# A change to a kernel

A Trainium2 kernel in raw Bass. Each change is traced through the code before it is run; then its result is given, and at the end why.

## The inputs

From the reference program:

~~~python
kernel_name = 'mk_pixart_seq_d4_seqx_r4_bf41e4'
~~~

The reference program's inputs, by name, type and shape:

~~~text
x: float32 [4, 512, 256]
cond_1024: float32 [4, 256]
ctx_1024: float32 [4, 64, 256]
mask_BxS2_bf0: bool [4, 64]
L0_xcond_w_ada: float32 [256, 2304]
L0_xcond_b_ada: float32 [2304]
L0_xcond_w_qkv: float32 [256, 768]
L0_xcond_b_qkv: float32 [768]
L0_xcond_w_so: float32 [256, 256]
L0_xcond_b_so: float32 [256]
L0_xcond_w_q: float32 [256, 256]
L0_xcond_b_q: float32 [256]
L0_xcond_w_kv: float32 [256, 512]
L0_xcond_b_kv: float32 [512]
L0_xcond_w_co: float32 [256, 256]
L0_xcond_b_co: float32 [256]
L0_xcond_w_m1: float32 [256, 2048]
L0_xcond_b_m1: float32 [2048]
L0_xcond_w_m2: float32 [1024, 256]
L0_xcond_b_m2: float32 [256]
L1_xcond_W_mod: float32 [256, 1536]
L1_xcond_b_mod: float32 [1536]
L1_xcond_W_qkv: float32 [256, 768]
L1_xcond_b_qkv: float32 [768]
L1_xcond_W_proj: float32 [256, 256]
L1_xcond_b_proj: float32 [256]
L1_xcond_W_qc: float32 [256, 256]
L1_xcond_b_qc: float32 [256]
L1_xcond_W_kvc: float32 [256, 512]
L1_xcond_b_kvc: float32 [512]
L1_xcond_W_cproj: float32 [256, 256]
L1_xcond_b_cproj: float32 [256]
L1_xcond_W_mlp1: float32 [256, 1024]
L1_xcond_b_mlp1: float32 [1024]
L1_xcond_W_mlp2: float32 [1024, 256]
L1_xcond_b_mlp2: float32 [256]
L2_xcond_ada_w: float32 [256, 1536]
L2_xcond_ada_b: float32 [1536]
L2_xcond_qkv_w: float32 [256, 768]
L2_xcond_qkv_b: float32 [768]
L2_xcond_sa_proj_w: float32 [256, 256]
L2_xcond_sa_proj_b: float32 [256]
L2_xcond_q_w: float32 [256, 256]
L2_xcond_q_b: float32 [256]
L2_xcond_kv_w: float32 [256, 512]
L2_xcond_kv_b: float32 [512]
L2_xcond_ca_proj_w: float32 [256, 256]
L2_xcond_ca_proj_b: float32 [256]
L2_xcond_fc1_w: float32 [256, 1024]
L2_xcond_fc1_b: float32 [1024]
L2_xcond_fc2_w: float32 [1024, 256]
L2_xcond_fc2_b: float32 [256]
L3_xcond_ln_gamma: float32 [256]
L3_xcond_ln_beta: float32 [256]
L3_xcond_Wq: float32 [256, 256]
L3_xcond_Wk: float32 [256, 256]
L3_xcond_Wv: float32 [256, 256]
L3_xcond_router_W: float32 [768, 3]
L3_xcond_router_b: float32 [3]
L3_xcond_e_w1: float32 [3, 768, 512]
L3_xcond_e_b1: float32 [3, 512]
L3_xcond_e_w2: float32 [3, 512, 256]
L3_xcond_e_b2: float32 [3, 256]
L3_xcond_gate_w1: float32 [768, 256]
L3_xcond_gate_b1: float32 [256]
L3_xcond_gate_w2: float32 [256, 256]
L3_xcond_gate_b2: float32 [256]
L3_xcond_out_w: float32 [256, 256]
L3_xcond_out_b: float32 [256]
~~~

## The kernel

This version passes the check below. Parts that the changes do not touch are left out, as marked.

~~~python
from contextlib import ExitStack
import numpy as np
import concourse.bass as bass
from concourse import mybir
F32 = mybir.dt.float32
F32R = mybir.dt.float32r
U8 = mybir.dt.uint8
U32 = mybir.dt.uint32
ALU = mybir.AluOpType
ACT = mybir.ActivationFunctionType
AX = mybir.AxisListType
P = 128
NB, T, C = 4, 512, 256
NT, KC = T // P, C // P
NH, HD = 16, 16
NQ = NH // 4
S2 = 64
SHIFT, TOPK = 64, 16
SCALE = float(HD) ** -0.5
# ... lines 20 to 22 left out
NX = 3
RH = 512
RC = RH // P
# ... lines 26 to 41 left out
ADA = [18, 12, 12]
# ... lines 43 to 47 left out
HIDC = 8
# ... lines 49 to 54 stand in the diff
    def at(self, layer, b, k):
        base = self.first + sum(NB * n for n in self.per[:layer])
        assert base + k > 0
        return b * self.per[layer] + (base + k)
    def end(self, layer):
        return self.first + sum(NB * n for n in self.per[: layer + 1])
def build(nc, a, out):
    with ExitStack() as ctx:
        def sb(name, shape, dt=F32):
            return ctx.enter_context(nc.sbuf_tensor(name, shape, dt))
        def sem(name):
            return ctx.enter_context(nc.semaphore(name))
# ... lines 67 to 75 stand in the diff
        xn = sb("xn", [P, NT, C])
        v_aug = sb("v_aug", [P, NT, NH, 2 * HD])
# ... lines 78 to 83 left out
        zeros = sb("zeros", [P, C])
# ... lines 85 to 88 left out
        cond_s = sb("cond_s", [P, KC, NB])
# ... lines 90 to 97 left out
        mv = sb("mv", [P, NT, 2])
# ... lines 99 to 104 stand in the diff
        mrow_words = sb("mrow_words", [1, NB * S2 // 4], U32)
# ... lines 106 to 115 left out
        bank = ctx.enter_context(nc.psum_tensor("bank", [P, 8, T], F32))
        A, B, O, X = 0, 2, 6, 7
        def place(at, *shape):
            n = int(np.prod(shape))
            v = weights[:, at:at + n]
            if len(shape) == 2:
                v = v.rearrange("p (k n) -> p k n", k=shape[0])
            if len(shape) == 3:
# ... lines 124 to 159 stand in the diff
        xT = work[:, 0:2, :]
        uT = work[:, 2:4, :]
# ... lines 162 to 166 left out
        p_one = sb("p_one", [P, T])
        p_tm = [p_one[:, :], wf[:, 3 * T:4 * T]]
# ... lines 169 to 183 stand in the diff
        consts = sem("consts"); const_r = sem("const_r")
# ... lines 185 to 187 left out
        ada_ps = sem("ada_ps"); ada_ok = sem("ada_ok"); mask_ok = sem("mask_ok")
# ... lines 189 to 194 stand in the diff
        ln_rstd = sig("ln_rstd", *n_ln)
# ... lines 196 to 204 left out
        qk_lo = sig("qk_lo", 4, 4, 4, 0)
        v_ps = sig("v_ps", 2, 2, 2, 0)
        v_ok = sig("v_ok", 2, 2, 2, 0)
        s_ps = sig("s_ps", *(NQ * u for u in UNITS), 0)
        s_max = sig("s_max", *(NQ * u for u in UNITS), 0)
        mT_ps = sig("mT_ps", NQ, NQ, NQ, 0)
        mT_hi = sig("mT_hi", NQ, NQ, NQ, 0)
        mT_lo = sig("mT_lo", NQ, NQ, NQ, 0)
        st_ps = sig("st_ps", *(NQ * 2 * k for k in KCH), 0)
# ... lines 214 to 219 stand in the diff
        ctx2_ok = sig("ctx2_ok", 1, 1, 1, 1)
# ... lines 221 to 248 left out
        def kxn(ap):
# ... lines 250 to 263 stand in the diff
        ROWS = [
            [("bv", a["L0_xcond_b_qkv"][2 * C:]), ("bvx", a["L0_xcond_b_kv"][C:]), ("bco", a["L0_xcond_b_co"]),
             ("bm2", a["L0_xcond_b_m2"])],
            [("bv", a["L1_xcond_b_qkv"][2 * C:]), ("bvx", a["L1_xcond_b_kvc"][C:]), ("bco", a["L1_xcond_b_cproj"]),
             ("bm2", a["L1_xcond_b_mlp2"])],
            [("bv", a["L2_xcond_qkv_b"][2 * C:]), ("bvx", a["L2_xcond_kv_b"][C:]), ("bco", a["L2_xcond_ca_proj_b"]),
# ... lines 270 to 276 stand in the diff
            for name, src in ROWS[L]:
                eng.dma_start(W[L][name], src.partition_broadcast(P)).then_inc(d_w[L], 16)
            if L < 3:
                eng.wait_ge(so_zero, L + 1)
                so = SO[L].rearrange("(q j d) n -> j d q n", j=4, d=HD)
                for j in range(4):
                    eng.dma_start(W[L]["so"][32 * j:32 * j + HD, :, :], so[j]).then_inc(d_w[L], 16)
# ... lines 284 to 292 stand in the diff
        def _(sp):
            for name, (inp, at, n) in VECS.items():
                src = a[inp]
                if len(src.shape) == 2:
# ... lines 297 to 303 stand in the diff
                sp.dma_start(xv[:, 0:NT - 1, :], a["x"][b, FULL, :].rearrange("(t p) c -> p t c", p=P)).then_inc(d_x, 16)
                sp.dma_start(xv[0:SHIFT, NT - 1, :], a["x"][b, T - SHIFT:, :]).then_inc(d_x, 16)
# ... lines 306 to 312 stand in the diff
                with sp.Fori(0, NB) as b:
                    for i in range(4):
                        sp.wait_ge(qk_hi.sem, qk_hi.at(L, b, i + 1))
# ... lines 316 to 349 stand in the diff
                xv = x_all[:, bass.ds(b * (NT * C), NT * C)].rearrange("p (t c) -> p t c", t=NT)
                ob = out[bass.ds(b, 1), :, :].rearrange("o s c -> (o s) c")
                sp.dma_start(ob[FULL, :].rearrange("(t p) c -> p t c", p=P), xv[:, 0:NT - 1, :]).then_inc(d_out, 16)
                sp.dma_start(ob[T - SHIFT:T, :], xv[0:SHIFT, NT - 1, :]).then_inc(d_out, 16)
                sp.dma_start(ob[0:SHIFT, :], xv[SHIFT:P, NT - 1, :]).then_inc(d_out, 16)
            sp.wait_ge(d_out, 16 * 3 * NB)
        @blk.gpsimd
        def _(po):
            n = [0]
            def link(ins):
                n[0] += 1
                ins.then_inc(pool_chain, 1)
                po.wait_ge(pool_chain, n[0])
# ... lines 363 to 382 left out
            link(po.memset(ones_pair[0:S2, 0:HD], 1.0))
# ... lines 384 to 389 stand in the diff
            link(po.tensor_scalar(var_eps[:, 0:2], mv[:, 0:2, 1], EPS[1], None, ALU.add))
            po.tensor_tensor(rstd[:, 0:2], var_eps[:, 0:2], half_neg[:, 0:2], ALU.pow).then_inc(ctx_rstd, 1)
            fresh()
            po.wait_ge(ada_ps, 3)
            po.memset(W[1]["so"], 0.0).then_inc(so_zero, 1)
            for L in range(4):
# ... lines 396 to 400 left out
                with po.Fori(0, NB) as b:
# ... lines 402 to 429 left out
                    else:
# ... lines 431 to 435 left out
                        for g, blk_no in enumerate(GATES[L]):
# ... lines 437 to 442 left out
                            po.wait_ge(bg_ok.sem, bg_ok.at(L, b, j))
                        po.wait_ge(kx_ok.sem, kx_ok.at(L, b, 1))
                        for k in range(KC):
                            i = po.tensor_tensor(k_bd[:, k, :, :], kxT[:, k, :].unsqueeze(1).to_broadcast([P, 8, S2]),
                                                 head_mask[:, :].unsqueeze(2).to_broadcast([P, 8, S2]), ALU.mult)
# ... lines 448 to 453 stand in the diff
                        add_bias(1, 2)
                    fresh()
        @blk.tensor
        def _(pe):
            mm = nc.tensor.matmul
            def wait(s, L, b, k):
                pe.wait_ge(s.sem, s.at(L, b, k))
            def apart():
                pe.sem_inc(apart_pe, 1)
            pe.sem_inc(p_used.sem, 1)
            pe.sem_inc(vx_ps.sem, 1)
            pe.wait_ge(consts, 1)
            pe.wait_ge(d_vecs, 16 * len(VECS))
# ... lines 467 to 476 stand in the diff
            for v in range(2):
# ... lines 478 to 497 left out
            for L in range(3):
                w = W[L]
                pe.wait_ge(d_w[L], 16 * N_LOADS[L])
                with pe.Fori(0, NB) as b:
# ... lines 502 to 529 left out
                    for t in range(NT):
                        for k in range(KC):
                            i = mm(bank[:, A + t // 2, (t % 2) * C:(t % 2 + 1) * C], hT[:, k, t * P:(t + 1) * P], w["qkv"][:, k, 2 * C:3 * C],
# ... lines 533 to 557 stand in the diff
                            wait(mT_lo, L, b, g)
                        else:
                            wait(vx_ok, L, b, 1)
# ... lines 561 to 612 stand in the diff
                    transposes(L, b, 1)
# ... lines 614 to 649 left out
# ... lines 650 to 655 stand in the diff
# ... lines 656 to 670 left out
            for m in range(NX * RC + 2):
                for k in range(KC):
                    e = m // RC
                    lhs = g1_anchor[:, k, (m - NX * RC) * P:(m - NX * RC + 1) * P] if m >= NX * RC else w1_anchor[e][:, k, (m % RC) * P:(m % RC + 1) * P]
# ... lines 675 to 680 left out
            with pe.Fori(0, NB) as b:
# ... lines 682 to 716 left out
                def hidden(m):
# ... lines 718 to 724 stand in the diff
                    wait(act_ok, L, b, RC * (e + 1))
                    for t in range(NT):
# ... lines 727 to 731 left out
                        if t % 2:
# ... lines 733 to 738 stand in the diff
                    i = nc.tensor.transpose(bank[:, X, t * NX:(t + 1) * NX], logT[:, t * P:(t + 1) * P], ident[0:NX, 0:NX])
# ... lines 740 to 759 left out
        def _(ac):
            act = nc.scalar.activation
# ... lines 762 to 767 stand in the diff
            cv = VECS["cond"][1]
            cond_cols = vecs[:, cv:cv + NB * KC].rearrange("p (b k) -> p k b", b=NB)
            act(cond_s[:, :, :], cond_cols, ACT.Silu).then_inc(cond_ok, 1)
# ... lines 771 to 776 left out
            def to_feature(L, b, j):
                for k in range(KC):
# ... lines 779 to 784 left out
                    else:
# ... lines 786 to 788 left out
# ... lines 789 to 800 stand in the diff
                        nc.scalar.copy(gate_rows[:, blk_no, :], bank[:, X, 0:C]).then_inc(gate_ok.sem, 1)
# ... lines 802 to 808 left out
# ... lines 809 to 836 stand in the diff
                        wait(qx_ps, L, b, m + 1)
                        act(qT[:, m, :], bank[:, B + m, :], ACT.Identity, bias=vecs[:, qv + m:qv + m + 1]).then_inc(qx_ok.sem, 1)
# ... lines 839 to 859 left out
                    for m in range(HIDC):
                        at = 2 * m if L == 0 else m
                        wait(up_ps, L, b, at + 1)
                        if m == 0:
                            wait(ox_ps, L, b, 2)
                        act(hid[:, m, :], bank[:, B + at % 4, :], fn, bias=vecs[:, mv_ + m:mv_ + m + 1]).then_inc(act_ok.sem, 1)
# ... lines 866 to 871 stand in the diff
            with ac.Fori(0, NB) as b:
                wait(kx_ps, L, b, 1)
                nc.scalar.copy(kxT[:, :, :], bank[:, X, 0:KC * S2].rearrange("p (k s) -> p k s", k=KC)).then_inc(kx_ok.sem, 1)
# ... lines 875 to 908 left out
        def _(dv):
            n = [0]
            V = nc.vector
            def link(ins):
                n[0] += 1
                ins.then_inc(dve_chain, 1)
                dv.wait_ge(dve_chain, n[0])
# ... lines 916 to 918 left out
            def wait(s, L, b, k):
                dv.wait_ge(s.sem, s.at(L, b, k))
            def apart():
                dv.sem_inc(apart_dve, 1)
            dv.sem_inc(ox_ok.sem, 1)
# ... lines 924 to 931 stand in the diff
            link(V.tensor_scalar(mask_row[0:1, :, :], mrow_words[:, :].bitcast(U8).rearrange("p (b s) -> p b s", b=NB), MASKED, None, ALU.mult))
# ... lines 933 to 982 left out
            for L in range(3):
# ... lines 984 to 986 left out
                with dv.Fori(0, NB) as b:
# ... lines 988 to 998 left out
                    for h in range(2):
                        ps = bank[h * S2:(h + 1) * S2, X, 0:C].rearrange("p (r e d) -> p r e d", e=2, d=HD)[:, :, h, :]
                        bv = w["bvx"].rearrange("p (r e d) -> p r e d", e=2, d=HD)[h * S2:(h + 1) * S2, :, h, :]
# ... lines 1002 to 1011 left out
                    for h in range(2):
                        wait(v_ps, L, b, h + 1)
                        for t in range(2):
                            i = V.tensor_tensor(v_aug[:, 2 * h + t, :, 0:HD],
                                                bank[:, A + h, t * C:(t + 1) * C].rearrange("p (h d) -> p h d", d=HD),
                                                w["bv"].rearrange("p (h d) -> p h d", d=HD), ALU.add)
# ... lines 1018 to 1033 stand in the diff
                            dv.wait_ge(d_mput[s], b * 64 + (L * NB * 64 + 32 * ((g - 1) // 2 + 1)))
# ... lines 1035 to 1049 stand in the diff
                        for t in range(NT):
# ... lines 1051 to 1143 left out
                            V.tensor_scalar(xn[:, t, :], w["b2"][:, 0, :], pr[:, t, 0:1], None, ALU.mult).then_inc(dve_chain, 1)
                        else:
                            V.scalar_tensor_tensor(out=xn[:, t, :], in0=w["b2"][:, e, :], scalar=pr[:, t, e:e + 1], in1=xn[:, t, :],
                                                   op0=ALU.mult, op1=ALU.add).then_inc(dve_chain, 1)
# ... lines 1148 to 1172 left out
                    link(V.tensor_tensor(ps, ps, w["ob"].unsqueeze(1).to_broadcast([P, 2, C]), ALU.add))
# ... lines 1174 to 1195 left out
~~~

## The check

Each version is built for the chip and then run in the instruction-level simulator with its race detector on. The run must end, and the outputs must be finite and agree with the reference within bounds. A version can fail by a data race, a semaphore race, a deadlock, NaN or inf, wrong values, a read of memory that it has not written, or a refusal by the build. The simulator fills memory that was never written with NaN and refuses most reads of bytes that still belong to an earlier tile. The race detector takes semaphore waits and drains, with what follows from them, as order. Queue order serves between TensorE's matmuls and transposes, except in the row-tile case below; on another engine it does not order a compute instruction's write after an earlier compute instruction's read, whatever the distance. It also counts as data races, when nothing orders them, two engines on one PSUM bank and 32-partition quadrant, reads included; two matmuls from different row tiles of one tiling mode into one bank and quadrant; and two Pool instructions in which different Q7 cores both read or both write the same 16 partitions, the cores being counted from each operand's start partition. A wait on an engine's compute instruction covers its earlier compute instructions. Most reads of SBUF or PSUM bytes last written under another tensor's name are refused, padding included.

## Change 1, to the kernel above

~~~diff
--- before.py
+++ after.py
@@ -49,6 +49,22 @@
 UP = [16, 8, 8]
 UNITS = [4, 16, 16]
 KCH = [1, 4, 4]
+EARLY = 1536 + NQ * C + 2 * C + 4 * C + 2 * C + 4 * C
+EARLY1 = EARLY + UP[0] * KC * P + HIDC * C
+WORDS = EARLY1 + EARLY
+SLOTS = 3
+KS = 96
+MAX_ROW = 64
+LEAD = [8, 12, 12]
+OUT_DELAY, LOW_DELAY = 1, [1, 2, 2]
+def tiles_before(L, w):
+    return min(NQ * UNITS[L], UNITS[L] * (w // KCH[L] + 1) + (w % KCH[L]) * UNITS[L] // KCH[L] + LEAD[L])
+def tile_range(L, w):
+    return range(tiles_before(L, w - 1) if w > 0 else 0, tiles_before(L, w))
+def due_after(L, n, delay):
+    return [g for g in range(NQ) if n == min(NQ * UNITS[L] - 1, (g + 1) * UNITS[L] - 1 + delay)]
+def outs_in(L, w):
+    return [g for n in tile_range(L, w) for g in due_after(L, n, OUT_DELAY)]
 class Signal:
     def __init__(self, sem, per, first=0):
         self.sem, self.per, self.first = sem, per, first
@@ -67,9 +83,9 @@
         def sig(name, *per, first=0):
             return Signal(sem(name), per, first)
         x_all = sb("x_all", [P, NB * NT * C])
-        weights = sb("weights", [P, 23826])
-        q_stack = sb("q_stack", [P, 2, 4, T], F32R)
-        k_stack = sb("k_stack", [P, 2, 4, T], F32R)
+        weights = sb("weights", [P, WORDS])
+        q_stack = sb("q_stack", [P, SLOTS, 4, T], F32R)
+        k_stack = sb("k_stack", [P, SLOTS, 4, T], F32R)
         probs = sb("probs", [P, 2, 4, T])
         work = sb("work", [P, 4, T])
         hT = sb("hT", [P, KC, T])
@@ -99,6 +115,7 @@
         var_eps = sb("var_eps", [P, NT])
         rstd = sb("rstd", [P, NT])
         half_neg = sb("half_neg", [P, NT])
+        minus_one = sb("minus_one", [P, 1])
         nm = sb("nm", [P, NT, NH])
         diag = hT[:, 0, 0:KC * P].rearrange("p (k n) -> p k n", k=KC)
         top = sb("top", [P, 8, 2, 8])
@@ -124,36 +141,47 @@
                 v = v.rearrange("p (e k n) -> p e k n", e=shape[0], k=shape[1])
             return v, at + n
         W = [dict() for _ in range(4)]
-        START = [0, 11776, 0, 9728]
-        ends = []
         for L in range(3):
-            at = START[L]
+            at = (0, EARLY1, 0)[L]
             for name, shape in [("qkv", (KC, 3 * C)), ("so", (NQ, C)), ("qx", (KC, C)), ("kvx", (KC, 2 * C)),
-                                ("co", (KC, C)), ("m1", (KC, UP[L] * P)), ("m2", (HIDC, C)),
-                                ("bv", (C,)), ("bvx", (C,)), ("bco", (C,)), ("bm2", (C,))]:
+                                ("co", (KC, C)), ("bv", (C,)), ("bvx", (C,)), ("bco", (C,)), ("bm2", (C,))]:
                 W[L][name], at = place(at, *shape)
-            ends.append(at)
-        at = START[3]
-        for name, shape in [("q", (KC, C)), ("k", (KC, C)), ("v", (KC, C)), ("w1", (NX, 4, RH)), ("w2", (NX, RC, C)),
-                            ("g1", (4, C)), ("g2", (KC, C)), ("o", (KC, C)), ("r", (6, NX)),
-                            ("b2", (NX, C)), ("gb2", (C,)), ("ob", (C,))]:
+            assert at == (0, EARLY1, 0)[L] + EARLY
+            if L == 1:
+                at = EARLY
+            if L == 2:
+                at = EARLY + 2 * 2048
+            W[L]["m1"], at = place(at, KC, UP[L] * P)
+            if L == 2:
+                at = EARLY1
+            W[L]["m2"], at = place(at, HIDC, C)
+        at = EARLY
+        for name, shape in [("q", (KC, C)), ("k", (KC, C)), ("v", (KC, C)), ("g1", (4, C)), ("g2", (KC, C)), ("o", (KC, C)),
+                            ("gb2", (C,)), ("ob", (C,))]:
             W[3][name], at = place(at, *shape)
-        ends.append(at)
-        assert ends[0] <= START[1] and ends[2] <= START[3] and max(ends) <= 23826, ends
-        ADA_N = [n * P for n in ADA]
-        ada_w = [None, None, None]
-        w1_at = START[1]
-        ada_w[0], w1_at = place(w1_at, KC, ADA_N[0])
-        ada_w[1], w1_at = place(w1_at, KC, ADA_N[1])
-        assert w1_at <= 23826
-        ada_w[2] = probs[:, :, :, :].rearrange("p a b t -> p (a b t)")[:, 0:KC * ADA_N[2]].rearrange(
-            "p (k n) -> p k n", k=KC)
+        assert at <= EARLY + 2 * 2048
+        at = EARLY1 + 2048
+        for name, shape in [("w1_0", (4, RH)), ("r", (6, NX)), ("b2", (NX, C))]:
+            W[3][name], at = place(at, *shape)
+        assert at <= WORDS
+        W[3]["w2"], at = place(0, NX, RC, C)
+        assert at <= EARLY
+        at = EARLY + 2 * 2048
+        for e in (1, 2):
+            W[3][f"w1_{e}"], at = place(at, 4, RH)
+        assert at <= EARLY1 + 2048
         pf = probs[:, :, :, :].rearrange("p a b t -> p (a b t)")
+        wf = work[:, :, :].rearrange("p a t -> p (a t)")
+        n0, n1 = ADA[0] * P, ADA[1] * P
+        spare = weights[:, EARLY1:WORDS]
+        ada_w = [[spare[:, 0:n0], pf[:, 0:n0]],
+                 [spare[:, n0:n0 + n1], spare[:, n0 + n1:n0 + 2 * n1]],
+                 [pf[:, n0:n0 + n1], wf[:, 0:n1]]]
+        assert n0 + 2 * n1 <= EARLY and n0 + n1 <= 8 * T
         w1_anchor = [pf[:, e * KC * RH:(e + 1) * KC * RH].rearrange("p (k n) -> p k n", k=KC) for e in range(NX)]
         g1_anchor = pf[:, NX * KC * RH:NX * KC * RH + KC * C].rearrange("p (k n) -> p k n", k=KC)
         split = pf[:, 0:4 * T].rearrange("p (r s t) -> p r s t", r=2, s=2)
         hid = pf.rearrange("p (m t) -> p m t", m=8)
-        wf = work[:, :, :].rearrange("p a t -> p (a t)")
         score_sb = wf[:, 0:T]
         rest_sb = wf[:, T:2 * T]
         exp_sb = wf[:, 2 * T:3 * T]
@@ -169,15 +197,21 @@
         p_tm3 = p_one[:, 0:NT * S2].rearrange("p (t s) -> p t s", t=NT)
         pT3 = p_tm[1]
         v3 = v_aug[:, 0, :, :].rearrange("p h d -> p (h d)")[:, 0:C]
-        scratch = nc.dram_tensor("scratch", [2, 2, KC, P, T], F32, kind="Internal").ap()
+        q_scratch = nc.dram_tensor("q_scratch", [KC, P, 2, T], F32, kind="Internal").ap()
+        k_scratch = nc.dram_tensor("k_scratch", [KC, P, 2, T], F32, kind="Internal").ap()
+        kl_scratch = nc.dram_tensor("kl_scratch", [KC, P, T], F32, kind="Internal").ap()
         m_scratch = nc.dram_tensor("m_scratch", [2, 2, 4, T], F32, kind="Internal").ap()
-        stack_src = scratch.rearrange("w s c (h d) t -> w s c d h t", d=HD)
+        q_src = q_scratch.rearrange("c (h d) s t -> c (d s) h t", d=HD)
+        q_hi_src = q_scratch.rearrange("c (h d) s t -> c s d h t", d=HD)
+        k_src = k_scratch.rearrange("c (h d) s t -> c (d s) h t", d=HD)
+        kl_src = kl_scratch.rearrange("c (h d) t -> c d h t", d=HD)
         d_vecs = sem("d_vecs"); d_ctx = sem("d_ctx"); d_x = sem("d_x"); d_mask = sem("d_mask")
         d_ada = [sem(f"d_ada{i}") for i in range(3)]
         d_w = [sem(f"d_w{i}") for i in range(4)]
+        d_late = [sem(f"d_late{i}") for i in range(4)]
         d_anchor = sem("d_anchor")
-        d_split = [sem("d_split0"), sem("d_split1")]; d_stack = [sem("d_stack0"), sem("d_stack1")]
-        d_mput = [sem("d_mput0"), sem("d_mput1")]; d_mget = [sem("d_mget0"), sem("d_mget1")]
+        d_split = [sem("d_split0"), sem("d_split1")]; d_stack = [sem(f"d_stack{i}") for i in range(SLOTS)]
+        d_mput = [sem("d_mput0"), sem("d_mput1")]; d_mget = [sem(f"d_mget{i}") for i in range(SLOTS)]
         d_out = sem("d_out")
         pool_chain = sem("pool_chain"); dve_chain = sem("dve_chain"); act_chain = sem("act_chain")
         apart_pe = sem("apart_pe"); apart_pool = sem("apart_pool"); apart_dve = sem("apart_dve"); apart_sp = sem("apart_sp")
@@ -189,6 +223,15 @@
         so_zero = sem("so_zero")
         anc_ps = sem("anc_ps"); anc_ok = sem("anc_ok")
         d_rb = sem("d_rb")
+        def stack_done(L, b, g):
+            uses = len(range(g % SLOTS, NQ, SLOTS))
+            return b * (uses * 80) + (L * NB * uses * 80 + 80 * (g // SLOTS + 1))
+        def mget_done(L, b, g):
+            uses = len(range(g % SLOTS, NQ, SLOTS))
+            return b * (uses * 16) + (L * NB * uses * 16 + 16 * (g // SLOTS + 1))
+        def split_done(L, b, q_or_k, half):
+            each = 16 * (1 + q_or_k)
+            return b * (2 * each) + (L * NB * 2 * each + each * half)
         n_ln = (3, 3, 3, 1)
         now_ok = sig("now_ok", 1, 1, 1, 1)
         ln_var = sig("ln_var", *n_ln)
@@ -214,6 +257,7 @@
         p_ok = sig("p_ok", *(NQ * 2 * k for k in KCH), 0)
         p_used = sig("p_used", *(NQ * k for k in KCH), 0, first=1)
         o_ok = sig("o_ok", NQ, NQ, NQ, 0)
+        hd_ok = sig("hd_ok", NQ, NQ, NQ, 0)
         y_ps = sig("y_ps", 6, 6, 6, 0)
         y_ok = sig("y_ok", 3, 3, 3, 0, first=1)
         xb_ok = sig("xb_ok", 2, 2, 2, 0)
@@ -250,14 +294,21 @@
             return ap.rearrange("(k p) n -> p k n", p=P)
         LOADS = [
             [("qkv", kxn(a["L0_xcond_w_qkv"])), ("qx", kxn(a["L0_xcond_w_q"])), ("kvx", kxn(a["L0_xcond_w_kv"])),
-             ("co", kxn(a["L0_xcond_w_co"])), ("m1", kxn(a["L0_xcond_w_m1"])), ("m2", kxn(a["L0_xcond_w_m2"]))],
+             ("co", kxn(a["L0_xcond_w_co"]))],
             [("qkv", kxn(a["L1_xcond_W_qkv"])), ("qx", kxn(a["L1_xcond_W_qc"])), ("kvx", kxn(a["L1_xcond_W_kvc"])),
-             ("co", kxn(a["L1_xcond_W_cproj"])), ("m1", kxn(a["L1_xcond_W_mlp1"])), ("m2", kxn(a["L1_xcond_W_mlp2"]))],
+             ("co", kxn(a["L1_xcond_W_cproj"]))],
             [("qkv", kxn(a["L2_xcond_qkv_w"])), ("qx", kxn(a["L2_xcond_q_w"])), ("kvx", kxn(a["L2_xcond_kv_w"])),
-             ("co", kxn(a["L2_xcond_ca_proj_w"])), ("m1", kxn(a["L2_xcond_fc1_w"])), ("m2", kxn(a["L2_xcond_fc2_w"]))],
+             ("co", kxn(a["L2_xcond_ca_proj_w"]))],
             [("q", kxn(a["L3_xcond_Wq"])), ("k", kxn(a["L3_xcond_Wk"])), ("v", kxn(a["L3_xcond_Wv"])),
              ("g1", kxn(a["L3_xcond_gate_w1"][0:4 * P, :])), ("g2", kxn(a["L3_xcond_gate_w2"])),
-             ("o", kxn(a["L3_xcond_out_w"])), ("r", kxn(a["L3_xcond_router_W"]))],
+             ("o", kxn(a["L3_xcond_out_w"])), ("r", kxn(a["L3_xcond_router_W"])),
+             ("w1_0", kxn(a["L3_xcond_e_w1"][0, 0:4 * P, :]))],
+        ]
+        LATE = [
+            [("m1", kxn(a["L0_xcond_w_m1"])), ("m2", kxn(a["L0_xcond_w_m2"]))],
+            [("m1", kxn(a["L1_xcond_W_mlp1"])), ("m2", kxn(a["L1_xcond_W_mlp2"]))],
+            [("m1", kxn(a["L2_xcond_fc1_w"])), ("m2", kxn(a["L2_xcond_fc2_w"]))],
+            [("w1_1", kxn(a["L3_xcond_e_w1"][1, 0:4 * P, :])), ("w1_2", kxn(a["L3_xcond_e_w1"][2, 0:4 * P, :]))],
         ]
         SO = [a["L0_xcond_w_so"], a["L1_xcond_W_proj"], a["L2_xcond_sa_proj_w"]]
         BSO = [a["L0_xcond_b_so"], a["L1_xcond_b_proj"], a["L2_xcond_sa_proj_b"]]
@@ -270,7 +321,8 @@
              ("bm2", a["L2_xcond_fc2_b"])],
             [("gb2", a["L3_xcond_gate_b2"]), ("ob", a["L3_xcond_out_b"])],
         ]
-        N_LOADS = [len(LOADS[L]) + 5 + len(ROWS[L]) for L in range(3)] + [len(LOADS[3]) + len(ROWS[3]) + 3 * NX]
+        N_LOADS = [len(LOADS[L]) + 5 + len(ROWS[L]) for L in range(3)] + [len(LOADS[3]) + len(ROWS[3]) + NX]
+        N_LATE = [2, 2, 2, 2 + NX]
         def load_layer(eng, L):
             for name, src in LOADS[L]:
                 eng.dma_start(W[L][name], src).then_inc(d_w[L], 16)
@@ -284,9 +336,13 @@
                 eng.dma_start(W[L]["so"][HD:HD + 1, 0, :], BSO[L].rearrange("(a n) -> a n", a=1)).then_inc(d_w[L], 16)
             else:
                 for e in range(NX):
-                    eng.dma_start(W[3]["w1"][:, e, :, :], kxn(a["L3_xcond_e_w1"][e, 0:4 * P, :])).then_inc(d_w[3], 16)
-                    eng.dma_start(W[3]["w2"][:, e, :, :], kxn(a["L3_xcond_e_w2"][e])).then_inc(d_w[3], 16)
                     eng.dma_start(W[3]["b2"][:, e, :], a["L3_xcond_e_b2"][e].partition_broadcast(P)).then_inc(d_w[3], 16)
+        def load_late(eng, L):
+            for name, src in LATE[L]:
+                eng.dma_start(W[L][name], src).then_inc(d_late[L], 16)
+            if L == 3:
+                for e in range(NX):
+                    eng.dma_start(W[3]["w2"][:, e, :, :], kxn(a["L3_xcond_e_w2"][e])).then_inc(d_late[3], 16)
         ADA_SRC = [a["L0_xcond_w_ada"], a["L1_xcond_W_mod"], a["L2_xcond_ada_w"]]
         FULL = slice(SHIFT, T - SHIFT)
         @blk.sync
@@ -297,7 +353,7 @@
                     src = src.rearrange("b n -> (b n)")
                 sp.dma_start(vec_rows[at:at + n, :], src[0:n * P].rearrange("(m p) -> m p", p=P)).then_inc(d_vecs, 16)
             for k in range(KC):
-                sp.dma_start(ada_w[0][:, k, :], kxn(ADA_SRC[0])[:, k, :]).then_inc(d_ada[0], 16)
+                sp.dma_start(ada_w[0][k], kxn(ADA_SRC[0])[:, k, :]).then_inc(d_ada[0], 16)
             sp.dma_start(ctx_tm[:, 0:2, :], a["ctx_1024"].rearrange("(g b) s c -> (b s) g c", g=2)).then_inc(d_ctx, 16)
             for b in range(NB):
                 xv = x_all[:, b * NT * C:(b + 1) * NT * C].rearrange("p (t c) -> p t c", t=NT)
@@ -306,7 +362,8 @@
                 sp.dma_start(xv[SHIFT:P, NT - 1, :], a["x"][b, 0:SHIFT, :]).then_inc(d_x, 16)
             sp.dma_start(mrow_words[:, :], a["mask_BxS2_bf0"].rearrange("(o b) s -> o (b s)", o=1)).then_inc(d_mask, 16)
             for L in (1, 2):
-                sp.dma_start(ada_w[L], kxn(ADA_SRC[L])).then_inc(d_ada[L], 16)
+                for k in range(KC):
+                    sp.dma_start(ada_w[L][k], kxn(ADA_SRC[L])[:, k, :]).then_inc(d_ada[L], 16)
             for L in range(3):
                 if L == 0:
                     sp.wait_ge(const_r, 1)
@@ -316,34 +373,40 @@
                         sp.wait_ge(qk_lo.sem, qk_lo.at(L, b, i + 1))
                         if i < 2:
                             sp.wait_ge(p_used.sem, p_used.at(L, b, 0))
-                        for s in range(2):
-                            sp.dma_start(scratch[i % 2, s, i // 2], split[:, i % 2, s, :]).then_inc(d_split[i % 2], 16)
-                    for s in range(2):
-                        sp.wait_ge(d_split[s], b * 64 + (L * NB * 64 + 64))
+                        c = i // 2
+                        if i % 2 == 0:
+                            sp.dma_start(q_scratch[c], split[:, 0, :, :]).then_inc(d_split[0], 16)
+                        else:
+                            sp.dma_start(k_scratch[c], split[:, 1, 0:1, :].to_broadcast([P, 2, T])).then_inc(d_split[1], 16)
+                            sp.dma_start(kl_scratch[c], split[:, 1, 1, :]).then_inc(d_split[1], 16)
                     def stack(g):
-                        c, h0 = g // 2, 4 * (g % 2)
-                        if g >= 2:
-                            sp.wait_ge(p_used.sem, p_used.at(L, b, (g - 1) * KCH[L]))
-                        sp.dma_start(q_stack[64:66, g % 2, :, :].bitcast(F32).rearrange("p h (a t) -> p (h a) t", a=2),
-                                     zeros[64:66, :].unsqueeze(1).to_broadcast([2, 8, C])).then_inc(d_stack[g % 2], 16)
-                        for r in range(4):
-                            sp.dma_start(q_stack[16 * r:16 * r + 16, g % 2, :, :].bitcast(F32),
-                                         stack_src[0, r % 2, c, :, h0:h0 + 4, :]).then_inc(d_stack[g % 2], 16)
-                            sp.dma_start(k_stack[16 * r:16 * r + 16, g % 2, :, :].bitcast(F32),
-                                         stack_src[1, r // 2, c, :, h0:h0 + 4, :]).then_inc(d_stack[g % 2], 16)
+                        c, h0, s = g // 2, 4 * (g % 2), g % SLOTS
+                        if g % 2 == 0:
+                            for i in range(2):
+                                sp.wait_ge(d_split[i], split_done(L, b, i, c + 1))
+                                sp.sem_inc(apart_sp, 1)
+                        if g >= SLOTS:
+                            sp.wait_ge(st_ps.sem, st_ps.at(L, b, (g - SLOTS + 1) * 2 * KCH[L]))
+                        sp.dma_start(q_stack[MAX_ROW:MAX_ROW + 2, s, :, :].bitcast(F32).rearrange("p h (a t) -> p (h a) t", a=2),
+                                     zeros[64:66, :].unsqueeze(1).to_broadcast([2, 8, C])).then_inc(d_stack[s], 16)
+                        sp.dma_start(q_stack[0:32, s, :, :].bitcast(F32), q_src[c, :, h0:h0 + 4, :]).then_inc(d_stack[s], 16)
+                        sp.dma_start(k_stack[0:32, s, :, :].bitcast(F32), k_src[c, :, h0:h0 + 4, :]).then_inc(d_stack[s], 16)
+                        sp.dma_start(q_stack[32:48, s, :, :].bitcast(F32), q_hi_src[c, 0, :, h0:h0 + 4, :]).then_inc(d_stack[s], 16)
+                        sp.dma_start(k_stack[32:48, s, :, :].bitcast(F32), kl_src[c, :, h0:h0 + 4, :]).then_inc(d_stack[s], 16)
                     def maxima(g):
                         sp.wait_ge(mT_hi.sem, mT_hi.at(L, b, g + 1))
                         sp.wait_ge(mT_lo.sem, mT_lo.at(L, b, g + 1))
                         for s, src in enumerate((m_hi, m_lo)):
                             sp.dma_start(m_scratch[g % 2, s], src).then_inc(d_mput[g % 2], 16)
                         sp.wait_ge(d_mput[g % 2], b * 64 + (L * NB * 64 + 32 * (g // 2 + 1)))
-                        sp.dma_start(q_stack[64:66, g % 2, :, :].bitcast(F32), m_scratch[g % 2]).then_inc(d_mget[g % 2], 16)
-                    stack(0)
-                    stack(1)
+                        sp.dma_start(q_stack[MAX_ROW:MAX_ROW + 2, g % SLOTS, :, :].bitcast(F32), m_scratch[g % 2]).then_inc(d_mget[g % SLOTS], 16)
+                    for g in range(SLOTS):
+                        stack(g)
                     for g in range(NQ):
                         maxima(g)
-                        if g + 2 < NQ:
-                            stack(g + 2)
+                        if g == 1:
+                            for later in range(SLOTS, NQ):
+                                stack(later)
             with sp.Fori(0, NB) as b:
                 sp.wait_ge(f_ok.sem, f_ok.at(3, b, 1))
                 sp.sem_inc(apart_sp, 1)
@@ -384,6 +447,7 @@
             link(po.memset(ones_pair[S2:P, HD:2 * HD], 1.0))
             link(po.memset(v_bd[:, :, :], 0.0))
             link(po.memset(half_neg[:, :], -0.5))
+            link(po.memset(minus_one[:, :], -1.0))
             link(po.memset(v_aug[:, :, :, HD:2 * HD], 1.0))
             po.sem_inc(consts, 1)
             po.wait_ge(ctx_var, 1)
@@ -448,6 +512,10 @@
                             if k == 0:
                                 link(i)
                         i.then_inc(kbd_ok.sem, 1)
+                        for g in range(NQ):
+                            po.wait_ge(o_ok.sem, o_ok.at(L, b, g + 1))
+                            link(po.tensor_tensor(p_one[:, :], p_one[:, :], minus_one[:, :].to_broadcast([P, T]), ALU.pow))
+                            po.tensor_tensor(work[:, g, :], work[:, g, :], p_one[:, :], ALU.mult).then_inc(hd_ok.sem, 1)
                         norm(1)
                         add_bias(0, 1)
                         norm(2)
@@ -467,10 +535,10 @@
             nc.tensor.transpose(bank[:, X, 0:NVEC], vec_rows[0:NVEC, :], ident[0:NVEC, 0:NVEC]).then_inc(vecs_ps, 1)
             pe.wait_ge(cond_ok, 1)
             for L in range(3):
-                pe.wait_ge(d_ada[L], 16 * (KC if L == 0 else 1))
+                pe.wait_ge(d_ada[L], 16 * KC)
                 for m in range(ADA[L]):
                     for k in range(KC):
-                        i = mm(bank[:, B + L, m * NB:(m + 1) * NB], ada_w[L][:, k, m * P:(m + 1) * P], cond_s[:, k, :],
+                        i = mm(bank[:, B + L, m * NB:(m + 1) * NB], ada_w[L][k][:, m * P:(m + 1) * P], cond_s[:, k, :],
                                start=(k == 0), stop=(k == KC - 1))
                 i.then_inc(ada_ps, 1)
             pe.wait_ge(d_ctx, 16)
@@ -533,25 +601,26 @@
                                    start=(k == 0), stop=(k == KC - 1))
                         if t % 2:
                             i.then_inc(v_ps.sem, 1)
-                    def scores(g):
-                        s = g % 2
-                        pe.wait_ge(d_stack[s], b * 288 + (L * NB * 288 + 144 * (g // 2 + 1)))
-                        for u in range(UNITS[L]):
-                            n = g * UNITS[L] + u
-                            if g == 0 and u < 2:
-                                wait(v_ok, L, b, u + 1)
-                            else:
-                                wait(s_max, L, b, n - 1)
-                            if L == 0:
-                                for j in range(4):
-                                    cols = slice(u * P, (u + 1) * P)
-                                    i = mm(bank[:, A + u % 2, j * P:(j + 1) * P], q_stack[0:66, s, j, cols], k_score[0:66, s, j, cols],
-                                           start=True, stop=True)
-                            else:
-                                j, t = u // 4, u % 4
-                                i = mm(bank[:, A + u % 2, :], q_stack[0:66, s, j, t * P:(t + 1) * P], k_stack[0:66, s, j, :],
+                    def score_tile(n):
+                        g, u = n // UNITS[L], n % UNITS[L]
+                        s = g % SLOTS
+                        if u == 0:
+                            pe.wait_ge(d_stack[s], stack_done(L, b, g))
+                        if n < 2:
+                            wait(v_ok, L, b, n + 1)
+                        else:
+                            wait(s_max, L, b, n - 1)
+                        if L == 0:
+                            for j in range(4):
+                                cols = slice(u * P, (u + 1) * P)
+                                i = mm(bank[:, A + n % 2, j * P:(j + 1) * P], q_stack[0:KS, s, j, cols], k_stack[0:KS, s, j, cols],
                                        start=True, stop=True)
-                            i.then_inc(s_ps.sem, 1)
+                        else:
+                            j, t = u // 4, u % 4
+                            i = mm(bank[:, A + n % 2, :], q_stack[0:KS, s, j, t * P:(t + 1) * P], k_stack[0:KS, s, j, :],
+                                   start=True, stop=True)
+                        i.then_inc(s_ps.sem, 1)
+                    def maxima_out(g):
                         wait(s_max, L, b, (g + 1) * UNITS[L])
                         if g > 0:
                             wait(mT_hi, L, b, g)
@@ -561,52 +630,55 @@
                         for t in range(NT):
                             i = nc.tensor.transpose(bank[0:4, X, t * P:(t + 1) * P], nm[:, t, 4 * g:4 * g + 4], ident[:, :])
                         i.then_inc(mT_ps.sem, 1)
-                    k_score = k_stack
-                    def weigh(g):
-                        s = g % 2
-                        pe.wait_ge(d_mget[s], b * 32 + (L * NB * 32 + 16 * (g // 2 + 1)))
-                        n2 = 2 * KCH[L]
-                        def key_scores(c):
-                            for hp in range(2):
-                                n = g * n2 + 2 * c + hp
-                                if n < 2:
-                                    wait(qk_lo, L, b, 4)
+                    def key_scores(w):
+                        g, c = w // KCH[L], w % KCH[L]
+                        s = g % SLOTS
+                        if c == 0:
+                            pe.wait_ge(d_mget[s], mget_done(L, b, g))
+                        for hp in range(2):
+                            n = 2 * w + hp
+                            if n < 2:
+                                wait(qk_lo, L, b, 4)
+                            else:
+                                wait(p_ok, L, b, n - 1)
+                            for j in (2 * hp, 2 * hp + 1):
+                                if L == 0:
+                                    for u in range(NT):
+                                        cols = slice(u * P, (u + 1) * P)
+                                        i = mm(bank[:, B + j, cols], k_stack[0:KS, s, j, cols], q_stack[0:KS, s, j, cols],
+                                               start=True, stop=True)
                                 else:
-                                    wait(p_ok, L, b, n - 1)
-                                for j in (2 * hp, 2 * hp + 1):
-                                    if L == 0:
-                                        for u in range(NT):
-                                            cols = slice(u * P, (u + 1) * P)
-                                            i = mm(bank[:, B + j, cols], k_stack[0:66, s, j, cols], q_stack[0:66, s, j, cols],
-                                                   start=True, stop=True)
-                                    else:
-                                        i = mm(bank[:, B + j, :], k_stack[0:66, s, j, c * P:(c + 1) * P], q_stack[0:66, s, j, :],
-                                               start=True, stop=True)
-                                i.then_inc(st_ps.sem, 1)
-                        key_scores(0)
-                        for c in range(KCH[L]):
-                            if c + 1 < KCH[L]:
-                                key_scores(c + 1)
-                            wait(p_ok, L, b, g * n2 + 2 * c + 2)
-                            n = g * KCH[L] + c
-                            if c == 0 and g > 0:
-                                wait(o_ok, L, b, g)
-                            if L == 0:
-                                for u in range(NT):
-                                    for j in range(4):
-                                        cols = slice(u * P, (u + 1) * P)
-                                        i = mm(bank[32 * j:32 * j + 32, O, cols], v_aug[:, u, 4 * g + j, :], probs[:, n % 2, j, cols],
-                                               start=True, stop=True)
-                            else:
+                                    i = mm(bank[:, B + j, :], k_stack[0:KS, s, j, c * P:(c + 1) * P], q_stack[0:KS, s, j, :],
+                                           start=True, stop=True)
+                            i.then_inc(st_ps.sem, 1)
+                    def weigh(w):
+                        g, c = w // KCH[L], w % KCH[L]
+                        wait(p_ok, L, b, 2 * w + 2)
+                        if c == 0 and g > 0:
+                            wait(o_ok, L, b, g)
+                        if L == 0:
+                            for u in range(NT):
                                 for j in range(4):
-                                    i = mm(bank[32 * j:32 * j + 32, O, :], v_aug[:, c, 4 * g + j, :], probs[:, n % 2, j, :],
-                                           start=(c == 0), stop=(c == KCH[L] - 1))
-                            i.then_inc(p_used.sem, 1)
-                    scores(0)
-                    for g in range(NQ):
-                        if g + 1 < NQ:
-                            scores(g + 1)
-                        weigh(g)
+                                    cols = slice(u * P, (u + 1) * P)
+                                    i = mm(bank[32 * j:32 * j + 32, O, cols], v_aug[:, u, 4 * g + j, :], probs[:, w % 2, j, cols],
+                                           start=True, stop=True)
+                        else:
+                            for j in range(4):
+                                i = mm(bank[32 * j:32 * j + 32, O, :], v_aug[:, c, 4 * g + j, :], probs[:, w % 2, j, :],
+                                       start=(c == 0), stop=(c == KCH[L] - 1))
+                        i.then_inc(p_used.sem, 1)
+                    steps = NQ * KCH[L]
+                    for step in range(steps):
+                        for n in tile_range(L, step):
+                            score_tile(n)
+                            for g in due_after(L, n, OUT_DELAY):
+                                maxima_out(g)
+                        if step == 0:
+                            key_scores(0)
+                        if step + 1 < steps:
+                            key_scores(step + 1)
+                        weigh(step)
+                    wait(hd_ok, L, b, NQ)
                     wait(o_ok, L, b, NQ)
                     wait(s_max, L, b, NQ * UNITS[L])
                     tm_out(L, b, lambda k, t: work[:, k, t * P:(t + 1) * P], lambda k: w["so"][:, k, :], NQ, y_ps)
@@ -650,6 +722,7 @@
                     wait(ox_ok, L, b, 2)
                     tm_out(L, b, lambda k, t: xT[:, k, t * P:(t + 1) * P], lambda k: w["co"][:, k, :], KC, y_ps)
                     transposes(L, b, 2)
+                    pe.wait_ge(d_late[L], 16 * N_LATE[L])
                     wait(h_ok, L, b, 6)
                     for m in range(UP[L]):
                         mc = (m % 2) * HIDC + m // 2 if L == 0 else m
@@ -718,7 +791,7 @@
                     if m >= 4:
                         wait(act_ok, L, b, m - 3)
                     for k in range(4):
-                        lhs = w["w1"][:, m // RC, k, (m % RC) * P:(m % RC + 1) * P] if m < NX * RC else w["g1"][:, k, (m - NX * RC) * P:(m - NX * RC + 1) * P]
+                        lhs = w[f"w1_{m // RC}"][:, k, (m % RC) * P:(m % RC + 1) * P] if m < NX * RC else w["g1"][:, k, (m - NX * RC) * P:(m - NX * RC + 1) * P]
                         i = mm(bank[:, B + m % 4, :], lhs, comb(k), start=(k == 0), stop=(k == 3))
                     i.then_inc(up_ps.sem, 1)
                 def expert(e):
@@ -733,6 +806,7 @@
                             i.then_inc(ex_out.sem, 1)
                 for m in range(RC):
                     hidden(m)
+                pe.wait_ge(d_late[3], 16 * N_LATE[3])
                 wait(rl_ok, L, b, 1)
                 apart()
                 for t in range(NT):
@@ -762,6 +836,7 @@
             def wait(s, L, b, k):
                 ac.wait_ge(s.sem, s.at(L, b, k))
             load_layer(ac, 0)
+            load_late(ac, 0)
             ac.wait_ge(vecs_ps, 1)
             nc.scalar.copy(vecs[:, :], bank[:, X, 0:NVEC]).then_inc(vecs_ok, 1)
             ac.wait_ge(vecs_ok, 1)
@@ -789,12 +864,10 @@
                         s, o = mod_now[:, sc:sc + 1], mod_now[:, sh:sh + 1]
                     act(hT[:, k, :], bank[:, A + k, :], ACT.Identity, bias=o, scale=s).then_inc(h_ok.sem, 1)
             for L in range(3):
-                if L == 1:
-                    ac.wait_ge(y_ps.sem, y_ps.end(0))
-                    load_layer(ac, 2)
-                if L == 2:
-                    ac.wait_ge(y_ps.sem, y_ps.end(1))
-                    load_layer(ac, 3)
+                if L > 0:
+                    ac.wait_ge(y_ps.sem, y_ps.end(L - 1))
+                    load_late(ac, L)
+                    load_layer(ac, L + 1)
                 with ac.Fori(0, NB) as b:
                     for g, blk_no in enumerate(GATES[L]):
                         wait(gate_ps, L, b, g + 1)
@@ -809,28 +882,28 @@
                     for i4 in range(4):
                         wait(qk_ps, L, b, i4 + 1)
                         if i4 >= 2:
-                            ac.wait_ge(d_split[i4 % 2], b * 64 + (L * NB * 64 + 32))
+                            ac.wait_ge(d_split[i4 % 2], split_done(L, b, i4 % 2, 1))
                         m = qv + (i4 % 2) * KC + i4 // 2
                         act(split[:, i4 % 2, 0, :].bitcast(F32R), bank[:, B + i4, :], ACT.Identity, bias=vecs[:, m:m + 1]).then_inc(qk_hi.sem, 1)
                     for s in range(2):
-                        ac.wait_ge(d_split[s], b * 64 + (L * NB * 64 + 64))
+                        ac.wait_ge(d_split[s], split_done(L, b, s, 2))
                     def max_high(g):
                         wait(mT_ps, L, b, g + 1)
                         if g > 0:
                             s = (g - 1) % 2
                             ac.wait_ge(d_mput[s], b * 64 + (L * NB * 64 + 32 * ((g - 1) // 2 + 1)))
                         nc.scalar.copy(m_hi.bitcast(F32R), bank[0:4, X, :]).then_inc(mT_hi.sem, 1)
-                    max_high(0)
-                    for g in range(NQ):
-                        if g + 1 < NQ:
-                            max_high(g + 1)
-                        for c in range(KCH[L]):
-                            n = g * KCH[L] + c
-                            for hp in range(2):
-                                wait(st_ps, L, b, 2 * n + hp + 1)
-                                if n >= 2 and hp == 0:
-                                    wait(p_used, L, b, n - 1)
-                                act(probs[:, n % 2, 2 * hp:2 * hp + 2, :], bank[:, B + 2 * hp:B + 2 * hp + 2, :], ACT.Exp, scale=SCALE).then_inc(p_ok.sem, 1)
+                    for g in outs_in(L, 0):
+                        max_high(g)
+                    for step in range(NQ * KCH[L]):
+                        for hp in range(2):
+                            wait(st_ps, L, b, 2 * step + hp + 1)
+                            if step >= 2 and hp == 0:
+                                wait(p_used, L, b, step - 1)
+                            act(probs[:, step % 2, 2 * hp:2 * hp + 2, :], bank[:, B + 2 * hp:B + 2 * hp + 2, :], ACT.Exp, scale=SCALE).then_inc(p_ok.sem, 1)
+                        for g in outs_in(L, step):
+                            if step > 0:
+                                max_high(g)
                     to_feature(L, b, 1)
                     qv = VECS[f"qx{L}"][1]
                     for m in range(KC):
@@ -866,6 +939,7 @@
             L = 3
             ac.dma_start(router_in[:, :], a["L3_xcond_router_b"].rearrange("(e o) -> e o", o=1), allow_slow_non_contiguous=True).then_inc(d_rb, 16)
             ac.wait_ge(y_ps.sem, y_ps.end(2))
+            load_late(ac, 3)
             for e in range(NX):
                 ac.dma_start(w1_anchor[e], kxn(a["L3_xcond_e_w1"][e, 4 * P:6 * P, :])).then_inc(d_anchor, 16)
             ac.dma_start(g1_anchor, kxn(a["L3_xcond_gate_w1"][4 * P:6 * P, :])).then_inc(d_anchor, 16)
@@ -924,8 +998,10 @@
             dv.sem_inc(y_ok.sem, 1)
             dv.sem_inc(f_ok.sem, 1)
             dv.wait_ge(consts, 1)
-            for s in range(2):
-                link(V.tensor_scalar(k_stack[64:P, s, :, :].rearrange("p h (a t) -> p (h a) t", a=2), zeros[64:P, :].unsqueeze(1).to_broadcast([64, 8, C]), 1.0, None, ALU.add))
+            for s in range(SLOTS):
+                link(V.tensor_scalar(k_stack[0:KS, s, :, :].rearrange("p h (a t) -> p (h a) t", a=2), zeros[0:KS, :].unsqueeze(1).to_broadcast([KS, 8, C]), 1.0, None, ALU.add))
+            for s in range(SLOTS):
+                link(V.tensor_copy(q_stack[0:KS, s, :, :].rearrange("p h (a t) -> p (h a) t", a=2), zeros[0:KS, :].unsqueeze(1).to_broadcast([KS, 8, C])))
             link(V.tensor_scalar(one_row[:, :], zeros[:, 0:P], ident[:, 0:1], None, ALU.add))
             dv.wait_ge(d_mask, 16)
             link(V.tensor_copy(mask_row[:, :, :], zeros[:, 0:NB * S2].rearrange("p (b s) -> p b s", b=NB)))
@@ -1018,16 +1094,17 @@
                             if t == 0:
                                 link(i)
                         i.then_inc(v_ok.sem, 1)
-                    def maxima(g):
-                        for u in range(UNITS[L]):
-                            wait(s_ps, L, b, g * UNITS[L] + u + 1)
-                            if L == 0:
-                                i = V.tensor_reduce(nm[:, u, 4 * g:4 * g + 4], bank[:, A + u % 2, :].rearrange("p (h s) -> p h s", h=4),
-                                                    AX.X, ALU.max, negate=True)
-                            else:
-                                h, t = 4 * g + u // 4, u % 4
-                                i = V.tensor_reduce(nm[:, t, h:h + 1], bank[:, A + u % 2, :], AX.X, ALU.max, negate=True)
-                            i.then_inc(s_max.sem, 1)
+                    def tile_maxima(n):
+                        g, u = n // UNITS[L], n % UNITS[L]
+                        wait(s_ps, L, b, n + 1)
+                        if L == 0:
+                            i = V.tensor_reduce(nm[:, u, 4 * g:4 * g + 4], bank[:, A + n % 2, :].rearrange("p (h s) -> p h s", h=4),
+                                                AX.X, ALU.max, negate=True)
+                        else:
+                            h, t = 4 * g + u // 4, u % 4
+                            i = V.tensor_reduce(nm[:, t, h:h + 1], bank[:, A + n % 2, :], AX.X, ALU.max, negate=True)
+                        i.then_inc(s_max.sem, 1)
+                    def max_low(g):
                         wait(mT_hi, L, b, g + 1)
                         if g > 0:
                             s = (g - 1) % 2
@@ -1035,15 +1112,23 @@
                         V.tensor_tensor(m_lo.bitcast(F32R), bank[0:4, X, :], m_hi, ALU.subtract).then_inc(mT_lo.sem, 1)
                     def heads(g):
                         wait(p_used, L, b, (g + 1) * KCH[L])
+                        if g > 0:
+                            wait(hd_ok, L, b, g)
                         apart()
-                        link(V.stream_shuffle(p_tm[0], bank[:, O, :], [HD + i % HD for i in range(32)]))
-                        link(V.reciprocal(p_tm[0], p_tm[0]))
-                        V.tensor_tensor(work[:, g, :], bank[:, O, :], p_tm[0], ALU.mult).then_inc(o_ok.sem, 1)
-                    maxima(0)
-                    for g in range(NQ):
-                        if g + 1 < NQ:
-                            maxima(g + 1)
-                        heads(g)
+                        link(V.stream_shuffle(p_one[:, :], bank[:, O, :], [HD + i % HD for i in range(32)]))
+                        V.tensor_copy(work[:, g, :], bank[:, O, :]).then_inc(o_ok.sem, 1)
+                    for step in range(NQ * KCH[L]):
+                        tiles = tile_range(L, step)
+                        turn = step > 0 and step % KCH[L] == 0
+                        if turn and not len(tiles):
+                            heads(step // KCH[L] - 1)
+                        for tile in tiles:
+                            tile_maxima(tile)
+                            if turn and tile == tiles[min(1, len(tiles) - 1)]:
+                                heads(step // KCH[L] - 1)
+                            for g in due_after(L, tile, LOW_DELAY[L]):
+                                max_low(g)
+                    heads(NQ - 1)
                     residual(L, b, 0, xv)
                     norm(L, b, 1, xv)
                     if L == 0:
~~~

### Trace

1. Hunks in order.
- Constants and helpers: `EARLY`, `EARLY1`, `WORDS`, `SLOTS = 3`, `KS = 96`, tile schedule functions.
- Allocation: `weights` to `WORDS`, stacks to three slots; `minus_one` added.
- Weight layout: early and late parts; `ada_w` becomes per-k views of `weights`, `probs`, `work`.
- DRAM scratch: `q_scratch`, `k_scratch`, `kl_scratch`; new semaphores `d_late`, third `d_stack`/`d_mget`, `hd_ok`; count functions.
- `LOADS`/`LATE`, `N_LOADS`, `N_LATE`, `load_late`.
- SP: per-k ada loads, split DMAs, five stack DMAs per group, `stack(3)` after `maxima(1)`.
- Pool: `minus_one` memset; reciprocal by `pow` and multiply into `work`.
- PE: ada operands, software-pipelined scores (banks A, A+1), key scores (B..B+3), weigh (O), `hd_ok` and `d_late` waits, `w1_e`.
- ACT: load placement, split waits, interleaved `max_high`.
- DVE: stack initialisation, interleaved `tile_maxima`, `max_low`, `heads`.

2. Weight layout. `EARLY` = 1536+1024+512+1024+512+1024 = 5632; `EARLY1` = 5632+4096+2048 = 11776; `WORDS` = 17408. L0 takes 0..5632, m1 to 9728, m2 to 11776. L1 early is 11776..17408, m1 5632..7680, m2 to 9728. L2 early is 0..5632, m1 9728..11776, m2 11776..13824. L3: 5632..9728; w1_0 13824..15872, r and b2 to 16658; w2 0..3072; w1_1 and w1_2 9728..13824. Every assert holds. `weights` shrinks by 25672 bytes while the two stacks grow by 16384 together, so space closes.

3. Does a load overwrite live weights? ACT waits `y_ps.end(L - 1)`, then loads late L and early L+1. At L=1 that covers 5632..9728 (old L0 m1) and 0..5632 (old L0 early), both read by PE before the last `y_ps` of layer 0. At L=2 it covers 9728..13824, 5632..9728 and 13824..16658: L0 m2, L1 early, L1 m1/m2, all finished. Late L3 hits only L2 regions after `y_ps.end(2)`.
The suspicious read is that of the L0 bias `bm2` at 5376..5632, now overwritten by L2's load, since its reader is left out. Before the change, L1's rows sat at 20480..21504 and L3's g1 (20480..21504) was loaded over them after `y_ps.end(1)`. That is the same kind of read and wait, in the layer loop, and the detector accepted it. The body of `add_bias` stays unseen, so a small doubt remains for L0.

4. Load counts. Layers 0..2: 4 + 4 rows + 5 = 13. L3: 8 + 2 + 3 = 13. `N_LATE` is 2, and 2+3 = 5 for L3; `load_late` issues exactly these. PE waits `d_late[L]` before m1. In L3 the first four `hidden` calls use `w1_0`, under `d_w[3]`; `d_late[3]` precedes w1_1 and w2. Closed.

5. Ada. n0 = 2304, n1 = 1536. `spare` uses 5376 of 5632; `pf` uses 3840 of 4096; `wf` 1536 of 2048. SP writes without a wait at the start; PE waits `16 * KC`, matching two DMAs each. `W[1]["so"]` is cleared only after `ada_ps` 3. `split` and `work` writers of the layer loop depend on PE work after ada. Prologue aliases in the left-out lines are not visible.

6. Split DMAs. q: one DMA per half, 16; k: two, 32; `split_done` gives `b*32 + L*128 + 16*half` and `b*64 + L*256 + 32*half`. ACT waits half 1 before writing i4=2 and 3, and SP issues those DMAs only after `qk_hi` 3 and 4. Thus the first half's increments all precede the second half's, and no mixed count meets the wait. ACT waits for half 2 before `Exp` overwrites probs slot 0. Next batch's scratch writes follow `p_used.at(L,b,0)`, and PE has by then waited for every `d_stack`. The skill's warning about two DMAs sharing one semaphore is answered: the waits ask for each pair's full total.

7. Stack contents. q rows 0..31 are (d,s) hi/lo against k hi twice; `(d s)` merges with step 512. Rows 32..47 pair q hi with k lo. Rows 64..65 meet k ones. Rows 48..63 and 66..95 were set by DVE to zero in q and one in k, so K=96 reads no unwritten bytes and adds zero. DVE init precedes the SP DMAs through hT, PE, ACT and `qk_hi`. Closed.

8. Slots. Slot 0 serves g=0 and 3; `stack_done` gives 80 then 160 per batch. `stack(3)` waits `st_ps` at 2*KCH, meaning all key scores of g=0 are complete, hence its score tiles and mget too. The maxima DMA for g follows `mT_lo`, after all score tiles of g, so the zero rows are no longer needed. m_scratch[0] rewritten at g=2: `maxima_out(2)` follows PE's `d_mget` wait for g=0. Closed.

9. Deadlock in L0? Tiles: step 0 has 0..11, step 1 has 12..15. Outs fall at n=4, 8, 12, 15. ACT does `max_high` 0, 1, exp 0, exp 1, then 2, 3. `key_scores(0)` needs mget 0 only; SP then gets `st_ps` 2 and issues `stack(3)`, which tile 12 needs in step 1. DVE does `max_low(2)` at 12, `heads(0)` after tile 13, needing `p_used` 1 from step 0. `heads(1)` runs at step 2 with no tiles, after `weigh(1)`; `weigh(2)` waits `o_ok` 2. It advances.

10. L1 and L2: `tiles_before` = 28+4w, full at w=9. Outs at 16, 32, 48, 63 (steps 0, 2, 6, 9). `key_scores(4)` runs at step 3, after out 1 in step 2. Tile 48 (slot 0 again) is step 6; `key_scores(3)` ran at step 2. ACT's `max_high(1)` follows exp(2), whose key scores come from PE step 1. DVE's `max_low(1)` follows tile 33, which PE reaches after `maxima_out(1)`. `heads(0)` after tile 41 needs `p_used` 4, given at step 3. Last: `heads(2)` at step 12, `heads(3)` after the loop. No cycle.

11. PSUM. Bank A+n%2 is reused after `s_max` n-1, counting tile n-2. B banks: n waits `p_ok` n-1, covering exp n-2. O: `weigh` with c=0 waits `o_ok` g, set on the second DVE read. X: ACT reads, then DVE under `mT_hi`; PE waits both shown or kept waits. Bank hazards close.

12. Pool normalisation. DVE links the shuffle into `p_one`, copies bank O into `work[:, g, :]`, raises `o_ok`. Pool's pow is linked before the multiply; both operands are SBUF, start at partition 0. Denominators are positive, so pow -1 is finite; row 16 becomes 1, as the bias row needs. DVE's next shuffle waits `hd_ok` g; the final use is covered by PE's `wait(hd_ok, L, b, NQ)`, then `y_ps`. Pool's later `norm(1)` depends on all heads anyway, so waiting there blocks nobody.

13. Names: `w` is shadowed only as a parameter in `weigh` and `key_scores`; DVE's `n` list is not rebound, as the loop uses `tile`. Closed.

14. No fault is established. The riskiest new access is the three-way use of `p_one`, closed by `wait(hd_ok, L, b, g)`. Remaining doubt lies in left-out prologue users of `work` and in `add_bias`. The forecast is a pass.

Verdict before the run: it passes the check (chance of passing: 77 in 100).

### Result

The version passed the check.

## Why change 1 passed

A near version failed with a data race:

~~~text
RaceCondition: Single-core race (core 0)
WRITE(weights) without proper synchronization with prior op WRITE(weights) that updates d_late2 to 16, but this WRITE only waited on d_late2 >= 0. Both are SDMA packets (numbered per (queue, engine) ring, over the whole run, in the order their producers registered them): prior is packets on HWDGE queue of Activation (qActDynamicHW) engines 0,1,2,3,4,5,6,7,8,9,10,11,12,13,14,15 (#43 on engine 0); current is packets on HWDGE queue of Activation (qActDynamicHW) engines 0,1,2,3,4,5,6,7,8,9,10,11,12,13,14,15 (#45 on engine 0): same ring (engine 0), but no packet from #43 up to (not including) #45 c [cut]
[cut]
~~~

From that version to this one:

~~~diff
--- before.py
+++ after.py
@@ -150,4 +150,6 @@
             if L == 1:
                 at = EARLY
+            if L == 2:
+                at = EARLY + 2 * 2048
             W[L]["m1"], at = place(at, KC, UP[L] * P)
             if L == 2:
~~~

The place most easily broken is layer 2's `m1`. At L = 2, ACT issues `load_late(ac, L)` and then `load_layer(ac, L + 1)` with no wait on `d_late[2]` between them. The two loads must therefore touch disjoint words of `weights`.

Layer 3's early block `q` to `ob` fills 5632..9728. `at = EARLY + 2 * 2048` puts layer 2's `m1` at 9728..11776; `m2` follows at 11776..13824 and `w1_0` starts at 13824. All are disjoint.

Without that line `m1` starts at `EARLY` and fills 5632..7680, under layer 3's `q`, `k`, `v` and part of `g1`. The near version's message fits. The prior write brings `d_late2` to 16, so it is `m1`, first in `LATE[2]`. The current write is two places later on the same ring (#43, #45). With `m2` between, it is likely `q`, first in `LOADS[3]`, at 5632.

The deciding rule is on the Trainium skill's DMA page and in the message: the same ring does not order two DMAs' writes; a wait on the first one's completion semaphore does.

In the old kernel, layer 2 ended at 9728, where layer 3 began, and `ends[2] <= START[3]` asserted it. The new asserts never compare layer 2's late block with layer 3's early one.

On a chip. No chip run of this version is shown, and a pass in the simulator leaves that open.

The trace in hindsight. The forecast was right. Steps 2 and 3 decided it: their ranges 9728..13824, 5632..9728 and 13824..16658 for the loads issued at L = 2 recount correctly and do not overlap. The trace tested each load only against older readers, never against the other load of the same turn, and step 14 named the `p_one` sharing as the riskiest access instead. Steps 3 and 5 left `add_bias` and prologue users of `work` open, as their lines are left out; the pass settles both for the simulator.

To carry over. When a weight layout is repacked and two layers' loads are issued back to back with no semaphore wait between them, list the ranges of all loads in flight together and check them against each other as well as against earlier readers.
